# A change to a kernel

A Trainium2 kernel in Tile. Each change is traced through the code before it is run; then its result is given, and at the end why.

## The inputs

The reference program's inputs, by name, type and shape:

~~~text
x: float32 [32, 128, 256]
ctx_1024: float32 [32, 128, 256]
mask_BxS2_ik0: int32 [32, 128]
g_xattn: float32 [2]
g_ffn: float32 [2]
L0_xattn_W_Q: float32 [256, 256]
L0_xattn_b_Q: float32 [256]
L0_xattn_W_K: float32 [256, 256]
L0_xattn_b_K: float32 [256]
L0_xattn_W_V: float32 [256, 256]
L0_xattn_b_V: float32 [256]
L0_xattn_W_O: float32 [256, 256]
L0_xattn_b_O: float32 [256]
L0_ffn_router_w: float32 [256, 8]
L0_ffn_router_b: float32 [8]
L0_ffn_W1: float32 [8, 256, 1024]
L0_ffn_b1: float32 [8, 1024]
L0_ffn_W2: float32 [8, 1024, 256]
L0_ffn_b2: float32 [8, 256]
L1_xattn_Wq: float32 [256, 256]
L1_xattn_Wk: float32 [256, 256]
L1_xattn_Wv: float32 [256, 256]
L1_ffn_router_w: float32 [8, 256]
L1_ffn_w_gate: float32 [8, 512, 256]
L1_ffn_w_up: float32 [8, 512, 256]
L1_ffn_w_down: float32 [8, 256, 512]
~~~

## The kernel

This version passes the check below. Parts that the changes do not touch are left out, as marked.

~~~python
from contextlib import ExitStack
import numpy as np
import concourse.bass as bass
import concourse.bacc as bacc
import concourse.tile as tile
from concourse import mybir
from concourse.bass_utils import run_bass_kernel_spmd
from concourse.masks import make_identity
F32 = mybir.dt.float32
F32R = mybir.dt.float32r
F16 = mybir.dt.float16
BF = mybir.dt.bfloat16
I32 = mybir.dt.int32
U32 = mybir.dt.uint32
AF = mybir.ActivationFunctionType
ALU = mybir.AluOpType
AX = mybir.AxisListType
PSUM = bass.MemoryType.PSUM
DRAM = bass.MemoryType.DRAM
S = 128
D = 256
H = 16
E = 8
PSC = 32768.0
def bcast_rows(ap, n):
    return bass.AP(tensor=ap.tensor, offset=ap.offset, ap=[[0, n]] + [list(p) for p in ap.ap])
class Ctx:
    pass
def split_weight(nc, k, pool, tmp, w, name, scale=1.0):
    raw = tmp.tile([128, 2, D], F32, name="wraw")
    nc.sync.dma_start(out=raw, in_=w.rearrange("(k p) n -> p k n", p=128))
    hi = pool.tile([128, 2, D], F32R, name=name + "_hi")
    lo = pool.tile([128, 2, D], F32R, name=name + "_lo")
    nc.scalar.activation(hi, raw, AF.Copy, scale=scale)
    nc.vector.scalar_tensor_tensor(lo, raw, scale, hi.bitcast(F32), ALU.mult, ALU.subtract)
    return hi, lo
def mm3(nc, out, pairs, tail=None):
    n = len(pairs) * 3
    i = 0
    for (ah, al), (bh, bl) in pairs:
        for a, b in ((ah, bh), (al, bh), (ah, bl)):
            nc.tensor.matmul(out, a, b, start=(i == 0), stop=(i == n - 1 and tail is None))
# ... lines 43 to 71 stand in the diff
            bq = wp.tile([128, 2], F32, name="bq")
            bk = wp.tile([128, 2], F32, name="bk")
# ... lines 74 to 110 stand in the diff
                nc.sync.dma_start(
# ... lines 112 to 254 stand in the diff
    nc.sync.dma_start(out=k.rw, in_=A[f"L{layer}_router_w"].rearrange("(k p) e -> p k e", p=128))
    if layer == 0:
        k.rb = pool.tile([128, 2, E], F32, name="rb")
        for b in range(2):
            nc.sync.dma_start(out=k.rb[:, b, :], in_=bcast_rows(A["L0_router_b"], 128))
    k.base = pool.tile([128, E], F32, name=f"base{layer}")
    nc.vector.tensor_copy(k.base, k.eoff)
    k.gates = pool.tile([128, k.NB, 2], F32, name=f"gates{layer}")
    k.table = k.dram.tile([k.TBL, 1], I32, name=f"table{layer}")
# ... lines 264 to 307 stand in the diff
        ix[:, :, 0:2].unsqueeze(3).to_broadcast([128, 2, 2, E]),
        ALU.is_equal,
    )
    if layer == 0:
        ed = p.tile([128, 2], F32, name="ed")
        nc.vector.tensor_tensor(ed, mx[:, :, 1], mx[:, :, 0], ALU.subtract)
        nc.scalar.activation(ed, ed, AF.Exp)
        g0 = p.tile([128, 2], F32, name="g0")
        nc.vector.tensor_scalar(g0, ed, 1.0, None, ALU.add)
        nc.vector.reciprocal(g0, g0)
        nc.vector.tensor_scalar(gt[:, :, 0], g0, k.tgf[:, 0:1], None, ALU.mult)
        nc.vector.tensor_tensor(gt[:, :, 1], ed, gt[:, :, 0], ALU.mult)
    else:
        ab = p.tile([128, 2, E], F32, name="ab")
        nc.vector.scalar_tensor_tensor(ab, lg, -1.0, lg, ALU.mult, ALU.max)
        z = p.tile([128, 2, 2], F32, name="z")
        dd = p.tile([128, 2, 2, E], F32, name="dd")
        ff = p.tile([128, 2, 2, E], F32, name="ff")
        kk = p.tile([128, 2, 2, E], F32, name="kk")
        nc.vector.tensor_tensor(
            dd,
            mx[:, :, 0:2].unsqueeze(3).to_broadcast([128, 2, 2, E]),
            lg.unsqueeze(2).to_broadcast([128, 2, 2, E]),
            ALU.subtract,
        )
        nc.vector.tensor_tensor(
            ff,
            ab.unsqueeze(2).to_broadcast([128, 2, 2, E]),
            mx[:, :, 0:2].unsqueeze(3).to_broadcast([128, 2, 2, E]),
            ALU.max,
        )
        nc.vector.scalar_tensor_tensor(kk, ff, 0.02, dd, ALU.mult, ALU.is_ge)
        nc.vector.tensor_tensor(kk[:, :, 1, :], kk[:, :, 1, :], oh[:, :, 0, :], ALU.is_gt)
        ddc = p.tile([128, 2, 2, E], F32, name="ddc")
        nc.vector.tensor_scalar(ddc, dd, 0.0, None, ALU.max)
        nc.scalar.activation(ddc, ddc, AF.Exp, scale=-1.0)
        nc.vector.tensor_tensor(ddc, ddc, kk, ALU.mult)
# ... lines 345 to 362 stand in the diff
    nc.vector.tensor_copy(pos, pf.rearrange("p b c -> p (b c)"))
    for b in range(2):
        for c in range(2):
            nc.gpsimd.indirect_dma_start(
                out=k.table[:, :],
                out_offset=bass.IndirectOffsetOnAxis(ap=pos[:, 2 * b + c:2 * b + c + 1], axis=0),
                in_=k.ids[:, 2 * g + b, c:c + 1],
                in_offset=None,
            )
def blocks_table(tc, k, layer, p):
    nc = tc.nc
    NBLK = k.NBLK
    cnt = p.tile([1, E], I32, name="cnt")
    nc.vector.scalar_tensor_tensor(cnt, k.base[0:1, :], float(k.BLK - 1), k.eoff[0:1, :], ALU.add, ALU.subtract)
    nc.vector.tensor_single_scalar(cnt, cnt, k.SH, ALU.arith_shift_right)
    nb = p.tile([1, E], F32, name="nb")
    nc.vector.tensor_copy(nb, cnt)
    end = p.tile([1, E], F32, name="end")
    nc.vector.tensor_tensor_scan(end, k.one8, nb, 0.0, ALU.mult, ALU.add)
    cmp = p.tile([1, NBLK, E], F32, name="cmp")
    nc.vector.tensor_tensor(
        cmp,
        end.unsqueeze(1).to_broadcast([1, NBLK, E]),
        k.iotab[:, 0, :].unsqueeze(2).to_broadcast([1, NBLK, E]),
        ALU.is_le,
    )
    eb = p.tile([1, NBLK], F32, name="eb")
    nc.vector.tensor_reduce(eb, cmp, AX.X, ALU.add)
    nc.vector.tensor_tensor(cmp, cmp, nb.unsqueeze(1).to_broadcast([1, NBLK, E]), ALU.mult)
    fin = p.tile([1, NBLK], F32, name="fin")
    nc.vector.tensor_reduce(fin, cmp, AX.X, ALU.add)
    nc.vector.scalar_tensor_tensor(fin, fin, -float(k.BLK), k.iotab[:, 1, :], ALU.mult, ALU.add)
    k.bstart = p.tile([1, NBLK], I32, name="bstart")
    nc.vector.scalar_tensor_tensor(k.bstart, eb, float(k.T), fin, ALU.mult, ALU.add)
    k.bexp = p.tile([1, NBLK], I32, name="bexp")
    nc.vector.tensor_scalar(k.bexp, eb, float(E - 1), None, ALU.min)
def experts(tc, k, A, layer, xprev, xout):
    nc = tc.nc
    F = 1024 if layer == 0 else 512
    NF = F // 128
    NU = 8
    BLK, NBLK, NS = k.BLK, k.NBLK, k.BLK // 128
    ET = mybir.EngineType
    with ExitStack() as es:
        def pool(name, bufs, **kw):
            return es.enter_context(tc.tile_pool(name=f"m{layer}{name}", bufs=bufs, **kw))
# ... lines 409 to 412 left out
        xp = pool("x", 2)
        hp = pool("h", 2)
        yp = pool("y", 3)
        psx = pool("psx", 1, space=PSUM)
        psh = pool("psh", 4, space=PSUM)
        psy = pool("psy", 3, space=PSUM)
        blocks_table(tc, k, layer, bp)
        ybuf = k.dram.tile([k.T * 2, D], F32, name=f"ybuf{layer}")
        if layer == 0:
            wu = A["L0_W1"].rearrange("e (k p) f -> e p k f", p=128)
            wd = A["L0_W2"].rearrange("e (c p) d -> e p c d", p=128)
        else:
            wu = A["L1_W_GU"].rearrange("e (k p) f -> e p k f", p=128)
            wd = A["L1_W_D"].rearrange("e (c p) d -> e p c d", p=128)
        class Blk:
            pass
        st = {}
        def issue(i):
            if k.last is None:
# ... lines 432 to 435 left out
        def issue_block(i):
            q = st[i] = Blk()
            se = nc.sync.value_load(k.bexp[0:1, i:i + 1], min_val=0, max_val=E - 1)
            ss = nc.sync.value_load(k.bstart[0:1, i:i + 1], min_val=0, max_val=k.TBL - BLK)
            q.idt = ip.tile([128, NS], I32, name="idt")
            nc.sync.dma_start(out=q.idt, in_=k.table[bass.ds(ss, BLK), :].rearrange("(p s) o -> p (s o)", s=NS))
            if layer == 0:
                q.b1 = ip.tile([128, NF], F32, name="b1")
                nc.sync.dma_start(out=q.b1, in_=A["L0_b1p"][bass.ds(se, 1)].rearrange("e p c -> p (e c)"))
                q.b2 = ip.tile([128, D], F32, name="b2")
                nc.sync.dma_start(out=q.b2, in_=A["L0_b2"][bass.ds(se, 1)].to_broadcast([128, D]))
            q.w1 = wr.tile([128, 2, 1024], F32, name="w1")
            nc.sync.dma_start(out=q.w1, in_=wu[bass.ds(se, 1)].rearrange("e p k f -> p (e k) f"))
            q.w2 = wr.tile([128, NF, D], F32, name="w2")
            k.last = nc.sync.dma_start(out=q.w2, in_=wd[bass.ds(se, 1)].rearrange("e p k f -> p (e k) f")).ins
            q.xg = xp.tile([128, NS, D], F32, name="xg")
            for s in range(NS):
                nc.gpsimd.indirect_dma_start(
                    out=q.xg[:, s, :], out_offset=None, in_=k.xln[:, :],
                    in_offset=bass.IndirectOffsetOnAxis(ap=q.idt[:, s:s + 1], axis=0),
                )
        def split1(i, c):
            q = st[i]
# ... lines 459 to 461 left out
            fs = slice(c * 256, c * 256 + 256)
            nc.scalar.copy(q.w1h[:, :, fs], q.w1[:, :, fs])
            nc.vector.tensor_tensor(q.w1l[:, :, fs], q.w1[:, :, fs], q.w1h[:, :, fs].bitcast(F32), ALU.subtract)
        def split2(i, c):
            q = st[i]
            if c == 0:
                q.w2h = ws.tile([128, NF, D], F32R, name="w2h")
                q.w2l = ws.tile([128, NF, D], F32R, name="w2l")
            n = NF // 4
            fs = slice(c * n, c * n + n)
            nc.scalar.copy(q.w2h[:, fs, :], q.w2[:, fs, :])
            nc.vector.tensor_tensor(q.w2l[:, fs, :], q.w2[:, fs, :], q.w2h[:, fs, :].bitcast(F32), ALU.subtract)
        def xside(i):
            q = st[i]
            q.xh = xp.tile([128, 2, BLK], F32R, name="xh")
            q.xl = xp.tile([128, 2, BLK], F32R, name="xl")
            px = psx.tile([128, 2, BLK], F32, name="px")
            for s in range(NS):
                for j in range(2):
                    nc.tensor.transpose(px[:, j, s * 128:s * 128 + 128], q.xg[:, s, j * 128:j * 128 + 128], k.ident)
            nc.scalar.copy(q.xh, px)
            nc.vector.tensor_tensor(q.xl, px, q.xh.bitcast(F32), ALU.subtract)
        def up(i, c):
            q = st[i]
            if c == 0:
                q.hh = hp.tile([128, NF, BLK], F32R, name="hh")
                q.hl = hp.tile([128, NF, BLK], F32R, name="hl")
            ph = psh.tile([128, 2, BLK], F32, name="ph")
            for j in range(2):
                f = 2 * c + j
                fs = slice(f * 128, f * 128 + 128)
                mm3(nc, ph[:, j, :], [((q.w1h[:, d, fs], q.w1l[:, d, fs]), (q.xh[:, d, :], q.xl[:, d, :])) for d in range(2)])
            q.ph = ph
        def ev1(i, c):
            q = st[i]
            ph = q.ph
            if layer == 0:
                n = 2
                hf = hp.tile([128, n, BLK], F32, name="hf", bufs=3)
                for j in range(2):
                    nc.scalar.activation(hf[:, j, :], ph[:, j, :], AF.Relu, bias=q.b1[:, 2 * c + j:2 * c + j + 1])
            else:
                n = 1
                hf = hp.tile([128, n, BLK], F32, name="hf", bufs=3)
                sg = hp.tile([128, BLK], F32, name="sg")
                nc.scalar.activation(sg, ph[:, 0, :], AF.Silu)
                nc.vector.tensor_tensor(hf[:, 0, :], sg, ph[:, 1, :], ALU.mult)
            q.hf = getattr(q, "hf", {})
            q.hf[c] = hf
        def ev2(i, c):
            q = st[i]
            hf = q.hf.pop(c)
            n = NF // 4
            cs = slice(n * c, n * c + n)
            (nc.vector.tensor_copy if layer == 0 else nc.scalar.copy)(q.hh[:, cs, :], hf)
            nc.vector.tensor_tensor(q.hl[:, cs, :], hf, q.hh[:, cs, :].bitcast(F32), ALU.subtract)
        def down(i, s):
            q = st[i]
            if s == 0:
                q.py = []
                q.ys = yp.tile([128, NS, D], F32, name="ys")
            ss = slice(s * 128, s * 128 + 128)
            py = psy.tile([128, D], F32, name="py")
            q.py.append(py)
            mm3(nc, py, [((q.hh[:, f, ss], q.hl[:, f, ss]), (q.w2h[:, f, :], q.w2l[:, f, :])) for f in range(NF)])
        def store(i, s):
            q = st[i]
            if layer == 0:
                nc.vector.tensor_tensor(q.ys[:, s, :], q.py[s], q.b2, ALU.add)
            else:
                nc.scalar.copy(q.ys[:, s, :], q.py[s])
            ins = nc.gpsimd.indirect_dma_start(
                out=ybuf[:, :],
                out_offset=bass.IndirectOffsetOnAxis(ap=q.idt[:, s:s + 1], axis=0),
# ... lines 536 to 538 left out
            tc.declare_no_dep(ins, group=f"ysc{layer}", reason="the rows of two scatters are disjoint")
            tc.add_to_no_dep_group(f"ysc{layer}", ins)
# ... lines 541 to 546 left out
        with tc.manual_schedule(engines={ET.PE, ET.DVE, ET.Activation}):
            for i in range(NBLK + 1):
# ... lines 549 to 574 left out
                if prev:
                    del st[i - 1]
        cp = pool("c", 4)
        yv = ybuf.rearrange("(t c) d -> t c d", c=2)
        for bi in range(k.NB):
            ts = slice(bi * 128, bi * 128 + 128)
            yt = cp.tile([128, 2, D], F32, name="yt")
            nc.sync.dma_start(out=yt, in_=yv[ts])
            xt = cp.tile([128, D], F32, name="xt")
            nc.scalar.dma_start(out=xt, in_=xprev[bi])
            xo = cp.tile([128, D], F32, name="xo")
            nc.vector.scalar_tensor_tensor(xo, yt[:, 0, :], k.gates[:, bi, 0:1], xt, ALU.mult, ALU.add)
            nc.vector.scalar_tensor_tensor(xo, yt[:, 1, :], k.gates[:, bi, 1:2], xo, ALU.mult, ALU.add)
            nc.sync.dma_start(out=xout[bi], in_=xo)
def consts(tc, k, A, pool):
    nc = tc.nc
    k.T = k.NB * 128
# ... lines 592 to 595 left out
    k.pad = pool.tile([128, n // 128], I32, name="pad")
    nc.gpsimd.memset(k.pad, 2 * k.T)
    k.zrow = pool.tile([2, D], F32, name="zrow")
    nc.gpsimd.memset(k.zrow, 0.0)
    k.iota8 = pool.tile([128, E], F32, name="iota8")
    nc.gpsimd.iota(k.iota8, [[1, E]], base=0, channel_multiplier=0, allow_small_or_imprecise_dtypes=True)
    k.eoff = pool.tile([128, E], F32, name="eoff")
    nc.vector.tensor_scalar(k.eoff, k.iota8, float(k.T), None, ALU.mult)
    k.iotab = pool.tile([1, 2, k.NBLK], F32, name="iotab")
    nc.gpsimd.iota(k.iotab[:, 0, :], [[1, k.NBLK]], base=0, channel_multiplier=0, allow_small_or_imprecise_dtypes=True)
    nc.gpsimd.iota(k.iotab[:, 1, :], [[k.BLK, k.NBLK]], base=0, channel_multiplier=0, allow_small_or_imprecise_dtypes=True)
    k.one8 = pool.tile([1, E], F32, name="one8")
    nc.vector.memset(k.one8, 1.0)
    k.ids = pool.tile([128, k.NB, 2], I32, name="ids")
    nc.gpsimd.iota(k.ids, [[256, k.NB], [1, 2]], base=0, channel_multiplier=2)
    k.ones = pool.tile([128, 128], BF, name="ones")
    nc.vector.memset(k.ones, 1.0)
    k.utri = pool.tile([128, 128], BF, name="utri")
    nc.gpsimd.affine_select(out=k.utri, in_=k.ones, pattern=[[1, 128]], compare_op=ALU.is_gt, fill=0.0, base=0, channel_multiplier=-1)
    k.ident = pool.tile([128, 128], F32, name="ident")
    make_identity(nc, k.ident)
    k.mhalf = pool.tile([128, 4], F32, name="mhalf")
    nc.vector.memset(k.mhalf, -0.5)
    k.tgx = pool.tile([128, 2], F32, name="tgx")
    k.tgf = pool.tile([128, 2], F32, name="tgf")
    nc.sync.dma_start(out=k.tgx, in_=bcast_rows(A["g_xattn"], 128))
    nc.sync.dma_start(out=k.tgf, in_=bcast_rows(A["g_ffn"], 128))
    nc.scalar.activation(k.tgx, k.tgx, AF.Tanh)
    nc.scalar.activation(k.tgf, k.tgf, AF.Tanh)
    cs = pool.tile([128, 128], F32, name="cs")
    nc.vector.memset(cs, 625.0)
    k.causal = pool.tile([128, 128], F32, name="causal")
    nc.gpsimd.affine_select(out=k.causal, in_=cs, pattern=[[-1, 128]], compare_op=ALU.is_ge, fill=1250.0, base=0, channel_multiplier=1)
    k.negdiag = pool.tile([128, 128], F32R, name="negdiag")
    nc.vector.tensor_scalar(k.negdiag, k.ident, -1600000.0, None, ALU.mult)
def body(tc, A, out, NB):
    nc = tc.nc
    k = Ctx()
    k.NB = NB
    with ExitStack() as es:
        const = es.enter_context(tc.tile_pool(name="const", bufs=1))
        k.dram = es.enter_context(tc.tile_pool(name="dram", bufs=1, space=DRAM))
        consts(tc, k, A, const)
        x1 = k.dram.tile([NB, S, D], F32, name="x1d")
# ... lines 640 to 649 stand in the diff
    c = np.ascontiguousarray
    a = {
        "x": g["x"],
        "ctxT": g["ctx_1024"].reshape(-1, D).T,
        "mask": g["mask_BxS2_ik0"],
        "g_xattn": g["g_xattn"],
        "g_ffn": g["g_ffn"],
        "L0_router_w": g["L0_ffn_router_w"],
        "L0_router_b": g["L0_ffn_router_b"],
        "L0_W1": g["L0_ffn_W1"],
        "L0_b1p": g["L0_ffn_b1"].reshape(E, 8, 128).transpose(0, 2, 1),
        "L0_W2": g["L0_ffn_W2"],
        "L0_b2": g["L0_ffn_b2"],
        "L1_W_Q": g["L1_xattn_Wq"],
        "L1_W_K": g["L1_xattn_Wk"],
        "L1_W_V": g["L1_xattn_Wv"],
        "L1_router_w": g["L1_ffn_router_w"].T,
        "L1_W_GU": np.stack(
            [g["L1_ffn_w_gate"].reshape(E, 4, 128, D), g["L1_ffn_w_up"].reshape(E, 4, 128, D)], axis=2
        ).reshape(E, 1024, D).transpose(0, 2, 1),
        "L1_W_D": g["L1_ffn_w_down"].transpose(0, 2, 1),
    }
    for n in ("W_Q", "b_Q", "W_K", "b_K", "W_V", "b_V", "W_O", "b_O"):
        a["L0_" + n] = g["L0_xattn_" + n]
    return {n: c(v) for n, v in a.items()}
def kernel(**inputs):
    arrays = host(inputs)
    NB = arrays["x"].shape[0]
    nc = bacc.Bacc("TRN2", target_bir_lowering=False, num_devices=1)
    A = {
        n: nc.dram_tensor(n, v.shape, mybir.dt.from_np(v.dtype), kind="ExternalInput").ap()
        for n, v in arrays.items()
    }
    out = nc.dram_tensor("out", (NB, S, D), F32, kind="ExternalOutput").ap()
    with tile.TileContext(nc) as tc:
        body(tc, A, out, NB)
    r = run_bass_kernel_spmd(nc, [arrays], core_ids=[0])
    return r.results[0]["out"]
~~~

## The check

Each version is built for the chip and then run in the instruction-level simulator with its race detector on. The run must end, and the outputs must be finite and agree with the reference within bounds. A version can fail by a data race, a semaphore race, a deadlock, NaN or inf, wrong values, a read of memory that it has not written, or a refusal by the build. The simulator fills memory that was never written with NaN and refuses most reads of bytes that still belong to an earlier tile. Tile gives a tile its slot at its first write; tiles of one tag take their slots in the order in which the code first writes them, while other ready work may be reordered; a deadlock over slots is found when the kernel is built.

## Change 1, to the kernel above

~~~diff
--- before.py
+++ after.py
@@ -43,29 +43,32 @@
             i += 1
     if tail is not None:
         nc.tensor.matmul(out, tail[0], tail[1], start=False, stop=True)
-def attention(tc, k, A, layer, xin, xout, after):
+def attention(tc, k, A, layer, xin, xout):
     nc = tc.nc
     NB = k.NB
+    NG = NB // 2
+    ET = mybir.EngineType
+    pre = f"L{layer}_"
     with ExitStack() as es:
         def pool(name, bufs, **kw):
             return es.enter_context(tc.tile_pool(name=f"a{layer}{name}", bufs=bufs, **kw))
         wp = pool("w", 1)
-        pre = f"L{layer}_"
         with tc.tile_pool(name=f"a{layer}tmp", bufs=2) as tmp:
             wq = split_weight(nc, k, wp, tmp, A[pre + "W_Q"], "wq", 0.25)
             wk = split_weight(nc, k, wp, tmp, A[pre + "W_K"], "wk")
             wv = split_weight(nc, k, wp, tmp, A[pre + "W_V"], "wv")
             if layer == 0:
                 wo = split_weight(nc, k, wp, tmp, A[pre + "W_O"], "wo")
-        kin = pool("kin", 2)
-        vp = pool("v", 6)
-        xp = pool("x", 4)
+        cp = pool("c", 2)
+        kp = pool("k", 2)
+        vp = pool("v", 2)
+        xp = pool("x", 6)
         qp = pool("q", 2)
-        pp = pool("p", 2)
+        pp = pool("p", 3)
         sm = pool("s", 4)
         rp = pool("r", 2)
-        psj = pool("psj", 2, space=PSUM)
-        pss = pool("pss", 3, space=PSUM)
+        psj = pool("psj", 3, space=PSUM)
+        pss = pool("pss", 2, space=PSUM)
         pst = pool("pst", 2, space=PSUM)
         psv = pool("psv", 1, space=PSUM)
         if layer == 0:
@@ -74,37 +77,63 @@
             nc.sync.dma_start(out=bq, in_=A["L0_b_Q"].rearrange("(m p) -> p m", p=128))
             nc.sync.dma_start(out=bk, in_=A["L0_b_K"].rearrange("(m p) -> p m", p=128))
             nc.vector.tensor_scalar(bq, bq, 0.25, None, ALU.mult)
-            bv = wp.tile([128, D], F32, name="bv")
-            nc.sync.dma_start(out=bv, in_=bcast_rows(A["L0_b_V"], 128))
+            bv = wp.tile([128, 2], F32, name="bv")
+            nc.sync.dma_start(out=bv, in_=A["L0_b_V"].rearrange("(m p) -> p m", p=128))
+            bvh = wp.tile([128, 2, 128], F32R, name="bvh")
+            bvl = wp.tile([128, 2, 128], F32R, name="bvl")
+            bvb = bv.unsqueeze(2).to_broadcast([128, 2, 128])
+            nc.vector.tensor_copy(bvh, bvb)
+            nc.vector.tensor_tensor(bvl, bvb, bvh.bitcast(F32), ALU.subtract)
+            pb = psj.tile([128, 2, 256], F32, name="pj")
+            mm3(nc, pb[:, 0, :], [((bvh[:, j, :], bvl[:, j, :]), (wo[0][:, j, :], wo[1][:, j, :])) for j in range(2)])
             bo = wp.tile([128, D], F32, name="bo")
             nc.sync.dma_start(out=bo, in_=bcast_rows(A["L0_b_O"], 128))
+            nc.vector.tensor_tensor(bo, bo, pb[:, 0, :], ALU.add)
             nc.vector.tensor_scalar(bo, bo, k.tgx[:, 0:1], None, ALU.mult)
         kbds = []
         for i in range(2):
             t = wp.tile([128, 2, 2, H, S], F32R, name=f"kbd{i}")
-            nc.vector.memset(t.bitcast(F32), 0.0)
+            (nc.vector if i else nc.gpsimd).memset(t.bitcast(F32), 0.0)
             kbds.append(t)
         ctxT = A["ctxT"].rearrange("(k p) t -> p k t", p=128)
-        def kv_side(g):
-            kbd = kbds[g % 2]
-            raw = kin.tile([128, 2, 256], F32, name="craw")
-            nc.sync.dma_start(out=raw, in_=ctxT[:, :, g * 256:(g + 1) * 256])
-            ch = kin.tile([128, 2, 256], F32R, name="ch")
-            cl = kin.tile([128, 2, 256], F32R, name="cl")
-            nc.gpsimd.tensor_copy(ch, raw)
-            nc.gpsimd.tensor_tensor(cl, raw, ch.bitcast(F32), ALU.subtract)
-            pk = psj.tile([128, 2, 256], F32, name="pj")
+        G = [Ctx() for _ in range(NG)]
+        B = [Ctx() for _ in range(NB)]
+        C = [Ctx() for _ in range(4 * NB)]
+        def load_ctx(g):
+            q = G[g]
+            q.craw = cp.tile([128, 2, 256], F32, name="craw")
+            nc.sync.dma_start(out=q.craw, in_=ctxT[:, :, g * 256:(g + 1) * 256])
+            if layer == 1:
+                q.vm = cp.tile([128, 256], I32, name="vm", bufs=3)
+                nc.sync.dma_start(out=q.vm, in_=bcast_rows(A["mask"][2 * g:2 * g + 2].rearrange("b s -> (b s)"), 128))
+        def load_x(g):
+            for b in range(2):
+                n = B[2 * g + b]
+                n.x = xp.tile([128, D], F32, name="x")
+                nc.sync.dma_start(out=n.x, in_=xin[2 * g + b])
+        def ctx_split(g):
+            q = G[g]
+            q.ch = cp.tile([128, 2, 256], F32R, name="ch")
+            q.cl = cp.tile([128, 2, 256], F32R, name="cl")
+            nc.scalar.copy(q.ch, q.craw)
+            nc.gpsimd.tensor_tensor(q.cl, q.craw, q.ch.bitcast(F32), ALU.subtract)
+        def k_mm(g):
+            q = G[g]
+            q.pk = psj.tile([128, 2, 256], F32, name="pj")
             for m in range(2):
                 ms = slice(m * 128, m * 128 + 128)
-                mm3(nc, pk[:, m, :], [((wk[0][:, j, ms], wk[1][:, j, ms]), (ch[:, j, :], cl[:, j, :])) for j in range(2)])
-            khl = kin.tile([128, 2, 2, 256], F32R, name="khl")
+                mm3(nc, q.pk[:, m, :], [((wk[0][:, j, ms], wk[1][:, j, ms]), (q.ch[:, j, :], q.cl[:, j, :])) for j in range(2)])
+        def k_ev(g):
+            q = G[g]
+            kbd = kbds[g % 2]
+            khl = kp.tile([128, 2, 2, 256], F32R, name="khl")
             if layer == 0:
                 for m in range(2):
-                    nc.scalar.activation(khl[:, m, 0, :], pk[:, m, :], AF.Identity, bias=bk[:, m:m + 1])
-                    nc.vector.scalar_tensor_tensor(khl[:, m, 1, :], pk[:, m, :], bk[:, m:m + 1], khl[:, m, 0, :].bitcast(F32), ALU.add, ALU.subtract)
+                    nc.scalar.activation(khl[:, m, 0, :], q.pk[:, m, :], AF.Identity, bias=bk[:, m:m + 1])
+                    nc.vector.scalar_tensor_tensor(khl[:, m, 1, :], q.pk[:, m, :], bk[:, m:m + 1], khl[:, m, 0, :].bitcast(F32), ALU.add, ALU.subtract)
             else:
-                nc.scalar.copy(khl[:, :, 0, :], pk)
-                nc.vector.tensor_tensor(khl[:, :, 1, :], pk, khl[:, :, 0, :].bitcast(F32), ALU.subtract)
+                nc.scalar.copy(khl[:, :, 0, :], q.pk)
+                nc.vector.tensor_tensor(khl[:, :, 1, :], q.pk, khl[:, :, 0, :].bitcast(F32), ALU.subtract)
             for h in range(H):
                 m, j = divmod(h, 8)
                 r = slice(16 * j, 16 * j + 16)
@@ -112,143 +141,242 @@
                     out=kbd[r, :, :, h, :].bitcast(F32),
                     in_=khl[r, m, :, :].rearrange("p l (b s) -> p l b s", b=2).bitcast(F32),
                 )
-            vbs = []
-            for b in range(2):
-                pv = psj.tile([128, 2, 256], F32, name="pj")
-                bs = slice(b * 128, b * 128 + 128)
-                mm3(nc, pv[:, 0, :], [((ch[:, j, bs], cl[:, j, bs]), (wv[0][:, j, :], wv[1][:, j, :])) for j in range(2)])
-                v = vp.tile([128, D], F32, name="v", bufs=2)
-                if layer == 0:
-                    nc.vector.tensor_tensor(v, pv[:, 0, :], bv, ALU.add)
-                else:
-                    nc.scalar.copy(v, pv[:, 0, :])
-                vb = vp.tile([128, H, 49], BF, name="vb")
-                v3 = v.rearrange("p (h d) -> p h d", h=H)
-                r1 = vp.tile([128, H, 16], F32, name="r1", bufs=2)
-                r2 = vp.tile([128, H, 16], F32, name="r2", bufs=2)
-                nc.gpsimd.memset(vb[:, :, 48:49], 1.0)
-                nc.gpsimd.tensor_copy(vb[:, :, 0:16], v3)
-                nc.gpsimd.tensor_tensor(r1, v3, vb[:, :, 0:16], ALU.subtract)
-                nc.gpsimd.tensor_copy(vb[:, :, 16:32], r1)
-                nc.gpsimd.tensor_tensor(r2, r1, vb[:, :, 16:32], ALU.subtract)
-                nc.gpsimd.tensor_copy(vb[:, :, 32:48], r2)
-                vbs.append(vb)
-            return kbd, vbs
-        def q_side(g):
-            vm = None
-            if layer == 1:
-                vm = xp.tile([128, 256], I32, name="vm", bufs=2)
-                nc.scalar.dma_start(out=vm, in_=bcast_rows(A["mask"][2 * g:2 * g + 2].rearrange("b s -> (b s)"), 128))
-            xs, rs = [], xp.tile([128, 2], F32, name="rs")
-            mv = xp.tile([128, 2, 2], F32, name="mv")
-            for b in range(2):
-                x = xp.tile([128, D], F32, name="x")
-                nc.scalar.dma_start(out=x, in_=xin[g * 2 + b])
-                st = xp.tile([128, 6], F32, name="st")
-                nc.vector.bn_stats(st, x)
-                nc.vector.bn_aggr(mv[:, b, :], st)
-                xs.append(x)
+        def v_mm(n):
+            q = G[n // 2]
+            b = B[n]
+            bs = slice(n % 2 * 128, n % 2 * 128 + 128)
+            b.pv = psj.tile([128, 2, 256], F32, name="pj")
+            mm3(nc, b.pv[:, 0, :], [((q.ch[:, j, bs], q.cl[:, j, bs]), (wv[0][:, j, :], wv[1][:, j, :])) for j in range(2)])
+        def v_ev(n):
+            b = B[n]
+            b.vb = vp.tile([128, H, 49], BF, name="vb", bufs=6)
+            p3 = b.pv[:, 0, :].rearrange("p (h d) -> p h d", h=H)
+            r1 = vp.tile([128, H, 16], F32, name="r1")
+            nc.gpsimd.memset(b.vb[:, :, 48:49], 1.0)
+            nc.scalar.copy(b.vb[:, :, 0:16], p3)
+            nc.vector.tensor_tensor(r1, p3, b.vb[:, :, 0:16], ALU.subtract)
+            nc.scalar.copy(b.vb[:, :, 16:32], r1)
+            nc.gpsimd.tensor_tensor(b.vb[:, :, 32:48], r1, b.vb[:, :, 16:32], ALU.subtract)
+        def ln_stats(x, mv):
+            st = xp.tile([128, 6], F32, name="st")
+            nc.vector.bn_stats(st, x)
+            nc.vector.bn_aggr(mv, st)
+        def ln_rs(mv, rs):
             nc.vector.tensor_scalar(rs, mv[:, :, 1], 1e-5, None, ALU.add)
             nc.gpsimd.tensor_tensor(rs, rs, k.mhalf[:, 0:2], ALU.pow)
-            pt = psj.tile([128, 2, 256], F32, name="pj")
+        def x_stats(g):
+            q = G[g]
+            q.mv = xp.tile([128, 2, 2], F32, name="mv")
+            q.rs = xp.tile([128, 2], F32, name="rs")
             for b in range(2):
-                xn = xp.tile([128, D], F32, name="xn")
-                nc.vector.tensor_scalar(xn, xs[b], mv[:, b, 0:1], rs[:, b:b + 1], ALU.subtract, ALU.mult)
+                ln_stats(B[2 * g + b].x, q.mv[:, b, :])
+            ln_rs(q.mv, q.rs)
+        def x_norm(g):
+            q = G[g]
+            q.px = psj.tile([128, 2, 256], F32, name="pj")
+            for b in range(2):
+                n = B[2 * g + b]
+                xn = xp.tile([128, D], F32, name="xn", bufs=3)
+                nc.vector.tensor_scalar(xn, n.x, q.mv[:, b, 0:1], q.rs[:, b:b + 1], ALU.subtract, ALU.mult)
+                if layer == 0:
+                    n.xb = xp.tile([128, D], F32, name="xb")
+                    nc.gpsimd.tensor_tensor(n.xb, n.x, bo, ALU.add)
                 for j in range(2):
-                    nc.tensor.transpose(pt[:, j, b * 128:b * 128 + 128], xn[:, j * 128:j * 128 + 128], k.ident)
-            xh = qp.tile([128, 2, 256], F32R, name="xh")
-            xl = qp.tile([128, 2, 256], F32R, name="xl")
-            nc.scalar.copy(xh, pt)
-            nc.vector.tensor_tensor(xl, pt, xh.bitcast(F32), ALU.subtract)
-            pq = psj.tile([128, 2, 256], F32, name="pj")
+                    nc.tensor.transpose(q.px[:, j, b * 128:b * 128 + 128], xn[:, j * 128:j * 128 + 128], k.ident)
+        def x_ev(g):
+            q = G[g]
+            q.xh = qp.tile([128, 2, 256], F32R, name="xh")
+            q.xl = qp.tile([128, 2, 256], F32R, name="xl")
+            nc.scalar.copy(q.xh, q.px)
+            nc.vector.tensor_tensor(q.xl, q.px, q.xh.bitcast(F32), ALU.subtract)
+        def q_mm(g):
+            q = G[g]
+            q.pq = psj.tile([128, 2, 256], F32, name="pj")
             for m in range(2):
                 ms = slice(m * 128, m * 128 + 128)
-                mm3(nc, pq[:, m, :], [((wq[0][:, j, ms], wq[1][:, j, ms]), (xh[:, j, :], xl[:, j, :])) for j in range(2)])
-            qh = qp.tile([128, 2, 256], F32R, name="qh")
-            ql = qp.tile([128, 2, 256], F32R, name="ql")
+                mm3(nc, q.pq[:, m, :], [((wq[0][:, j, ms], wq[1][:, j, ms]), (q.xh[:, j, :], q.xl[:, j, :])) for j in range(2)])
+        def q_ev(g):
+            q = G[g]
+            q.qh = qp.tile([128, 2, 256], F32R, name="qh")
+            q.ql = qp.tile([128, 2, 256], F32R, name="ql")
             if layer == 0:
                 for m in range(2):
-                    nc.scalar.activation(qh[:, m, :], pq[:, m, :], AF.Identity, bias=bq[:, m:m + 1])
-                    nc.vector.scalar_tensor_tensor(ql[:, m, :], pq[:, m, :], bq[:, m:m + 1], qh[:, m, :].bitcast(F32), ALU.add, ALU.subtract)
+                    nc.scalar.activation(q.qh[:, m, :], q.pq[:, m, :], AF.Identity, bias=bq[:, m:m + 1])
+                    nc.vector.scalar_tensor_tensor(q.ql[:, m, :], q.pq[:, m, :], bq[:, m:m + 1], q.qh[:, m, :].bitcast(F32), ALU.add, ALU.subtract)
             else:
-                nc.scalar.copy(qh, pq)
-                nc.vector.tensor_tensor(ql, pq, qh.bitcast(F32), ALU.subtract)
-            return xs, qh, ql, vm
-        def batch(g, b, kvs, qs):
-            kbd, vbs = kvs
-            xs, qh, ql, vm = qs
-            bs = slice(b * 128, b * 128 + 128)
-            bi = g * 2 + b
-            vb = vbs[b]
-            P = pp.tile([128, H, S], F32, name="P")
-            ph = pp.tile([128, H, S], F16, name="ph")
-            pl = pp.tile([128, H, S], F16, name="pl")
-            att = pp.tile([128, H, 16], F32, name="att")
-            nm = sm.tile([128, H], F32, name="nm")
+                nc.scalar.copy(q.qh, q.pq)
+                nc.vector.tensor_tensor(q.ql, q.pq, q.qh.bitcast(F32), ALU.subtract)
+        def mask(n):
+            b = B[n]
+            b.mk = sm.tile([128, S], F32R, name="mk")
+            vm = G[n // 2].vm[:, n % 2 * 128:n % 2 * 128 + 128]
+            nc.vector.scalar_tensor_tensor(b.mk, vm, -625.0, k.causal, ALU.mult, ALU.add)
+        def score(j):
+            n, c = divmod(j, 4)
+            q, b, e = G[n // 2], B[n], C[j]
+            kbd = kbds[(n // 2) % 2]
+            i = n % 2
+            bs = slice(i * 128, i * 128 + 128)
+            hs = slice(4 * c, 4 * c + 4)
+            m = c // 2
+            e.s = pss.tile([128, 4, S], F32, name="s")
+            tail = None
             if layer == 1:
-                mk = sm.tile([128, S], F32R, name="mk")
-                nc.vector.scalar_tensor_tensor(mk, vm[:, bs], -625.0, k.causal, ALU.mult, ALU.add)
-            for c in range(4):
-                hs = slice(4 * c, 4 * c + 4)
-                m = c // 2
-                s = pss.tile([128, 4, S], F32, name="s")
-                tail = None
-                if layer == 1:
-                    mb = mk[:, :]
-                    mb = bass.AP(tensor=mb.tensor, offset=mb.offset, ap=[list(mb.ap[0]), [0, 4], [1, S]])
-                    tail = (k.negdiag, mb)
-                mm3(nc, s, [((qh[:, m, bs], ql[:, m, bs]), (kbd[:, 0, b, hs, :], kbd[:, 1, b, hs, :]))], tail)
-                nc.vector.tensor_reduce(nm[:, hs], s, AX.X, ALU.max, negate=True)
-                for h in range(4):
-                    nc.scalar.activation(P[:, 4 * c + h, :], s[:, h, :], AF.Exp, bias=nm[:, 4 * c + h:4 * c + h + 1])
-            for c in range(4):
-                hs = slice(4 * c, 4 * c + 4)
-                t = pst.tile([128, 4, S], F32, name="t")
-                for h in range(4):
-                    nc.tensor.transpose(t[:, h, :], P[:, 4 * c + h, :], k.ident)
-                nc.scalar.activation(ph[:, hs, :], t, AF.Copy, scale=PSC)
-                nc.vector.scalar_tensor_tensor(pl[:, hs, :], t, PSC, ph[:, hs, :], ALU.mult, ALU.subtract)
-            for c in range(2):
-                o = psv.tile([128, 8, 49], F32, name="o")
-                for h in range(8):
-                    hh = 8 * c + h
-                    nc.tensor.matmul(o[:, h, :], ph[:, hh, :], vb[:, hh, :], start=True, stop=False)
-                    nc.tensor.matmul(o[:, h, :], pl[:, hh, :], vb[:, hh, :], start=False, stop=True)
-                rz = sm.tile([128, 8], F32, name="rz")
-                nc.vector.reciprocal(rz, o[:, :, 48])
-                os = sm.tile([128, 8, 16], F32, name="os")
-                nc.vector.tensor_reduce(os, o[:, :, 0:48].rearrange("p h (t d) -> p h d t", t=3), AX.X, ALU.add)
-                nc.vector.tensor_tensor(att[:, 8 * c:8 * c + 8, :], os, rz.unsqueeze(2).to_broadcast([128, 8, 16]), ALU.mult)
-            a2 = att.rearrange("p h d -> p (h d)")
-            x1 = xp.tile([128, D], F32, name="x1")
+                tail = (k.negdiag, b.mk.unsqueeze(1).to_broadcast([128, 4, S]))
+            mm3(nc, e.s, [((q.qh[:, m, bs], q.ql[:, m, bs]), (kbd[:, 0, i, hs, :], kbd[:, 1, i, hs, :]))], tail)
+        def smax(j):
+            e = C[j]
+            e.nm = sm.tile([128, 4], F32, name="nm")
+            nc.vector.tensor_reduce(e.nm, e.s, AX.X, ALU.max, negate=True)
+        def sexp(j):
+            e = C[j]
+            e.P = pp.tile([128, 4, S], F32, name="P")
+            for h in range(4):
+                nc.scalar.activation(e.P[:, h, :], e.s[:, h, :], AF.Exp, bias=e.nm[:, h:h + 1])
+        def ptr(j):
+            e = C[j]
+            e.t = pst.tile([128, 4, S], F32, name="t")
+            for h in range(4):
+                nc.tensor.transpose(e.t[:, h, :], e.P[:, h, :], k.ident)
+        def phi(j):
+            e = C[j]
+            e.ph = pp.tile([128, 4, S], F16, name="ph")
+            nc.scalar.activation(e.ph, e.t, AF.Copy, scale=PSC)
+        def plo(j):
+            e = C[j]
+            e.pl = pp.tile([128, 4, S], F16, name="pl")
+            nc.vector.scalar_tensor_tensor(e.pl, e.t, PSC, e.ph, ALU.mult, ALU.subtract)
+        def pvmm(j):
+            n, c = divmod(j, 4)
+            b, e = B[n], C[j]
+            if c % 2 == 0:
+                b.o = psv.tile([128, 8, 49], F32, name="o")
+            for h in range(4):
+                hh = 4 * c + h
+                nc.tensor.matmul(b.o[:, hh % 8, :], e.ph[:, h, :], b.vb[:, hh, :], start=True, stop=False)
+                nc.tensor.matmul(b.o[:, hh % 8, :], e.pl[:, h, :], b.vb[:, hh, :], start=False, stop=True)
+        def comb(n, c):
+            b = B[n]
+            if c == 0:
+                b.att = xp.tile([128, H, 16], F32, name="att", bufs=3)
+            rz = sm.tile([128, 8], F32, name="rz")
+            os = sm.tile([128, 8, 49], F32, name="os")
+            t1 = sm.tile([128, 8, 16], F32, name="t1")
+            nc.scalar.copy(os, b.o)
+            nc.vector.reciprocal(rz, os[:, :, 48])
+            nc.gpsimd.tensor_tensor(t1, os[:, :, 0:16], os[:, :, 16:32], ALU.add)
+            nc.gpsimd.tensor_tensor(t1, t1, os[:, :, 32:48], ALU.add)
+            nc.gpsimd.tensor_tensor(b.att[:, 8 * c:8 * c + 8, :], t1, rz.unsqueeze(2).to_broadcast([128, 8, 16]), ALU.mult)
+        def o_tr(n):
+            b = B[n]
+            a2 = b.att.rearrange("p h d -> p (h d)")
+            b.pa = psj.tile([128, 2, 256], F32, name="pj")
+            for j in range(2):
+                nc.tensor.transpose(b.pa[:, j, 0:128], a2[:, j * 128:j * 128 + 128], k.ident)
+        def o_ev(n):
+            b = B[n]
+            b.ah = qp.tile([128, 2, S], F32R, name="ah")
+            b.al = qp.tile([128, 2, S], F32R, name="al")
+            nc.scalar.copy(b.ah, b.pa[:, :, 0:128])
+            nc.vector.tensor_tensor(b.al, b.pa[:, :, 0:128], b.ah.bitcast(F32), ALU.subtract)
+        def o_mm(n):
+            b = B[n]
+            b.po = psj.tile([128, 2, 256], F32, name="pj")
+            mm3(nc, b.po[:, 0, :], [((b.ah[:, j, :], b.al[:, j, :]), (wo[0][:, j, :], wo[1][:, j, :])) for j in range(2)])
+        def resid(n):
+            b, q = B[n], G[n // 2]
+            b.x1 = xp.tile([128, D], F32, name="x1", bufs=3)
             if layer == 0:
-                pt = psj.tile([128, 2, 256], F32, name="pj")
+                nc.vector.scalar_tensor_tensor(b.x1, b.po[:, 0, :], k.tgx[:, 0:1], b.xb, ALU.mult, ALU.add)
+            else:
+                nc.vector.scalar_tensor_tensor(b.x1, b.att.rearrange("p h d -> p (h d)"), k.tgx[:, 1:2], b.x, ALU.mult, ALU.add)
+            nc.sync.dma_start(out=xout[n], in_=b.x1)
+            if n % 2 == 0:
+                q.mv2 = xp.tile([128, 2, 2], F32, name="mv2", bufs=2)
+                q.rs2 = xp.tile([128, 2], F32, name="rs2", bufs=2)
+            ln_stats(b.x1, q.mv2[:, n % 2, :])
+            nc.vector.tensor_scalar(q.rs2[:, n % 2:n % 2 + 1], q.mv2[:, n % 2, 1:2], 1e-5, None, ALU.add)
+            nc.gpsimd.tensor_tensor(q.rs2[:, n % 2:n % 2 + 1], q.rs2[:, n % 2:n % 2 + 1], k.mhalf[:, 0:1], ALU.pow)
+        def norm2(n):
+            b, q = B[n], G[n // 2]
+            i = n % 2
+            b.xn2 = rp.tile([128, D], F32, name="xn2", bufs=3)
+            nc.vector.tensor_scalar(b.xn2, b.x1, q.mv2[:, i, 0:1], q.rs2[:, i:i + 1], ALU.subtract, ALU.mult)
+            nc.sync.dma_start(
+                out=k.xln[n * 256:(n + 1) * 256, :].rearrange("(p c) d -> p c d", c=2),
+                in_=b.xn2.unsqueeze(1).to_broadcast([128, 2, D]),
+            )
+        def r_tr(g):
+            q = G[g]
+            q.pr = psj.tile([128, 2, 2, 128], F32, name="pj")
+            for b in range(2):
                 for j in range(2):
-                    nc.tensor.transpose(pt[:, j, 0:128], a2[:, j * 128:j * 128 + 128], k.ident)
-                ah = qp.tile([128, 2, S], F32R, name="ah")
-                al = qp.tile([128, 2, S], F32R, name="al")
-                nc.scalar.copy(ah, pt[:, :, 0:128])
-                nc.vector.tensor_tensor(al, pt[:, :, 0:128], ah.bitcast(F32), ALU.subtract)
-                po = psj.tile([128, 2, 256], F32, name="pj")
-                mm3(nc, po[:, 0, :], [((ah[:, j, :], al[:, j, :]), (wo[0][:, j, :], wo[1][:, j, :])) for j in range(2)])
-                xb = xp.tile([128, D], F32, name="xb")
-                nc.gpsimd.tensor_tensor(xb, xs[b], bo, ALU.add)
-                nc.vector.scalar_tensor_tensor(x1, po[:, 0, :], k.tgx[:, 0:1], xb, ALU.mult, ALU.add)
-            else:
-                nc.vector.scalar_tensor_tensor(x1, a2, k.tgx[:, 1:2], xs[b], ALU.mult, ALU.add)
-            nc.sync.dma_start(out=xout[bi], in_=x1)
-            return x1
-        NG = NB // 2
-        kv = {0: kv_side(0)}
-        qs = {0: q_side(0)}
+                    nc.tensor.transpose(q.pr[:, b, j, :], B[2 * g + b].xn2[:, j * 128:j * 128 + 128], k.ident)
+        def r_ev(g):
+            q = G[g]
+            q.xt = rp.tile([128, 2, 2, 128], F32, name="rxt")
+            nc.scalar.copy(q.xt, q.pr)
+        ev = {}
+        def at(s, fn, *a):
+            ev.setdefault(s, []).append((fn, a))
         for g in range(NG):
-            if g + 1 < NG:
-                kv[g + 1] = kv_side(g + 1)
-                qs[g + 1] = q_side(g + 1)
-            x1s = [batch(g, b, kv[g], qs[g]) for b in range(2)]
-            if after is not None:
-                router_scores(tc, k, layer, rp, psj, g, x1s)
-            del kv[g], qs[g]
+            s = 8 * (g - 1)
+            at(s - 6, load_ctx, g)
+            at(s - 4, load_x, g)
+            at(s, ctx_split, g)
+            at(s + 1, k_mm, g)
+            at(s + 2, k_ev, g)
+            at(s + 2, v_mm, 2 * g)
+            at(s + 3, v_ev, 2 * g)
+            at(s + 4, v_mm, 2 * g + 1)
+            at(s + 5, v_ev, 2 * g + 1)
+            at(s + 1, x_stats, g)
+            at(s + 3, x_norm, g)
+            at(s + 4, x_ev, g)
+            at(s + 5, q_mm, g)
+            at(s + 6, q_ev, g)
+            if layer == 1:
+                at(s + 6, mask, 2 * g)
+                at(s + 7, mask, 2 * g + 1)
+            for b in range(2):
+                n = 2 * g + b
+                s1 = 4 * n + 7
+                if layer == 0:
+                    at(s1, o_tr, n)
+                    at(s1 + 1, o_ev, n)
+                    at(s1 + 2, o_mm, n)
+                    s1 += 3
+                at(s1, resid, n)
+                at(s1 + 1, norm2, n)
+            s1 += 2
+            at(s1, r_tr, g)
+            at(s1 + 1, r_ev, g)
+            at(s1 + 2, router_logits, tc, k, layer, rp, psj, G[g], g)
+            at(s1 + 3, router_top, tc, k, layer, rp, psj, G[g], g)
+            at(s1 + 4, router_rank, tc, k, layer, rp, psj, G[g], g)
+            at(s1 + 5, router_place, tc, k, layer, rp, psj, G[g], g)
+        evac = (k_ev, v_ev, x_ev, q_ev, o_ev, resid, r_ev, router_top, router_place)
+        NJ = 4 * NB
+        with tc.manual_schedule():
+            for s in range(min(ev), max(ev) + 1):
+                if 0 <= s - 3 < NJ:
+                    plo(s - 3)
+                if 0 <= s - 1 < NJ:
+                    sexp(s - 1)
+                if 0 <= s < NJ:
+                    score(s)
+                if 0 <= s - 2 < NJ:
+                    ptr(s - 2)
+                    phi(s - 2)
+                if 0 <= s < NJ:
+                    smax(s)
+                todo = sorted(ev.get(s, []), key=lambda x: x[0] not in evac)
+                for fn, a in todo:
+                    fn(*a)
+                if 0 <= s - 3 < NJ:
+                    pvmm(s - 3)
+                    if (s - 3) % 2 == 1:
+                        comb((s - 3) // 4, (s - 3) % 4 // 2)
 def router_setup(tc, k, A, layer, pool):
     nc = tc.nc
     k.rw = pool.tile([128, 2, E], F32, name=f"rw{layer}")
@@ -264,44 +392,26 @@
     nc.sync.dma_start(out=k.table.rearrange("(p n) o -> p (n o)", p=128), in_=k.pad)
     k.xln = k.dram.tile([2 * k.T + 2, D], F32, name=f"xln{layer}")
     nc.sync.dma_start(out=k.xln[2 * k.T:2 * k.T + 2, :], in_=k.zrow)
-def router_scores(tc, k, layer, p, ps, g, x1s):
-    nc = tc.nc
-    mv = p.tile([128, 2, 2], F32, name="rmv")
-    rs = p.tile([128, 2], F32, name="rrs")
-    for b in range(2):
-        st = p.tile([128, 6], F32, name="rst")
-        nc.vector.bn_stats(st, x1s[b])
-        nc.vector.bn_aggr(mv[:, b, :], st)
-    nc.vector.tensor_scalar(rs, mv[:, :, 1], 1e-5, None, ALU.add)
-    nc.gpsimd.tensor_tensor(rs, rs, k.mhalf[:, 0:2], ALU.pow)
-    pt = ps.tile([128, 2, 2, 128], F32, name="pj")
-    for b in range(2):
-        xn = p.tile([128, D], F32, name="rxn")
-        nc.vector.tensor_scalar(xn, x1s[b], mv[:, b, 0:1], rs[:, b:b + 1], ALU.subtract, ALU.mult)
-        nc.scalar.dma_start(
-            out=k.xln[(2 * g + b) * 256:(2 * g + b + 1) * 256, :].rearrange("(p c) d -> p c d", c=2),
-            in_=xn.unsqueeze(1).to_broadcast([128, 2, D]),
-        )
-        for j in range(2):
-            nc.tensor.transpose(pt[:, b, j, :], xn[:, j * 128:j * 128 + 128], k.ident)
-    xt = p.tile([128, 2, 2, 128], F32, name="rxt")
-    nc.scalar.copy(xt, pt)
-    pl = ps.tile([128, 6, E], F32, name="pj", padded_shape=[128, 64, E])
+def router_logits(tc, k, layer, p, ps, q, g):
+    nc = tc.nc
+    q.pl = ps.tile([128, 2, E], F32, name="pj", padded_shape=[128, 64, E])
     for b in range(2):
         for j in range(2):
-            nc.tensor.matmul(pl[:, b, :], xt[:, b, j, :], k.rw[:, j, :], start=(j == 0), stop=(j == 1))
+            nc.tensor.matmul(q.pl[:, b, :], q.xt[:, b, j, :], k.rw[:, j, :], start=(j == 0), stop=(j == 1))
+def router_top(tc, k, layer, p, ps, q, g):
+    nc = tc.nc
     lg = p.tile([128, 2, E], F32, name="lg")
     if layer == 0:
-        nc.vector.tensor_tensor(lg, pl[:, 0:2, :], k.rb, ALU.add)
+        nc.vector.tensor_tensor(lg, q.pl[:, 0:2, :], k.rb, ALU.add)
     else:
-        nc.vector.tensor_copy(lg, pl[:, 0:2, :])
+        nc.vector.tensor_copy(lg, q.pl[:, 0:2, :])
     mx = p.tile([128, 2, E], F32, name="mx")
     ix = p.tile([128, 2, E], U32, name="ix")
     for b in range(2):
         nc.vector.max(out=mx[:, b, :], in_=lg[:, b, :])
         nc.vector.max_index(ix[:, b, :], mx[:, b, :], lg[:, b, :])
     gt = k.gates[:, 2 * g:2 * g + 2, :]
-    oh = p.tile([128, 2, 2, E], BF, name="oh")
+    oh = q.oh = p.tile([128, 2, 2, E], BF, name="oh")
     nc.vector.tensor_tensor(
         oh,
         k.iota8[:, :].unsqueeze(1).unsqueeze(1).to_broadcast([128, 2, 2, E]),
@@ -345,18 +455,24 @@
         nc.vector.tensor_reduce(z, ddc, AX.X, ALU.add)
         nc.vector.reciprocal(z, z)
         nc.vector.tensor_scalar(gt, z, k.tgf[:, 1:2], None, ALU.mult)
-    cc = p.tile([128, 2, E], BF, name="cc")
+    cc = q.cc = p.tile([128, 2, E], BF, name="cc")
     nc.vector.tensor_tensor(cc, oh[:, :, 0, :], oh[:, :, 1, :], ALU.add)
-    nc.tensor.matmul(pl[:, 2, :], k.utri, cc[:, 0, :], start=True, stop=True)
-    nc.tensor.matmul(pl[:, 3, :], k.utri, cc[:, 1, :], start=True, stop=False)
-    nc.tensor.matmul(pl[:, 3, :], k.ones, cc[:, 0, :], start=False, stop=True)
-    nc.tensor.matmul(pl[:, 4, :], k.ones, cc[:, 0, :], start=True, stop=False)
-    nc.tensor.matmul(pl[:, 4, :], k.ones, cc[:, 1, :], start=False, stop=True)
+def router_rank(tc, k, layer, p, ps, q, g):
+    nc = tc.nc
+    cc = q.cc
+    pr = q.pk2 = ps.tile([128, 3, E], F32, name="pj", padded_shape=[128, 64, E])
+    nc.tensor.matmul(pr[:, 0, :], k.utri, cc[:, 0, :], start=True, stop=True)
+    nc.tensor.matmul(pr[:, 1, :], k.utri, cc[:, 1, :], start=True, stop=False)
+    nc.tensor.matmul(pr[:, 1, :], k.ones, cc[:, 0, :], start=False, stop=True)
+    nc.tensor.matmul(pr[:, 2, :], k.ones, cc[:, 0, :], start=True, stop=False)
+    nc.tensor.matmul(pr[:, 2, :], k.ones, cc[:, 1, :], start=False, stop=True)
+def router_place(tc, k, layer, p, ps, q, g):
+    nc = tc.nc
     pe = p.tile([128, 2, E], F32, name="pe")
-    nc.vector.tensor_tensor(pe, pl[:, 2:4, :], k.base.unsqueeze(1).to_broadcast([128, 2, E]), ALU.add)
-    nc.vector.tensor_tensor(k.base, k.base, pl[:, 4, :], ALU.add)
+    nc.vector.tensor_tensor(pe, q.pk2[:, 0:2, :], k.base.unsqueeze(1).to_broadcast([128, 2, E]), ALU.add)
+    nc.vector.tensor_tensor(k.base, k.base, q.pk2[:, 2, :], ALU.add)
     pm = p.tile([128, 2, 2, E], F32, name="pm")
-    nc.vector.tensor_tensor(pm, oh, pe.unsqueeze(2).to_broadcast([128, 2, 2, E]), ALU.mult)
+    nc.vector.tensor_tensor(pm, q.oh, pe.unsqueeze(2).to_broadcast([128, 2, 2, E]), ALU.mult)
     pf = p.tile([128, 2, 2], F32, name="pf")
     nc.vector.tensor_reduce(pf, pm, AX.X, ALU.add)
     pos = p.tile([128, 4], I32, name="pos")
@@ -640,10 +756,10 @@
         x2 = k.dram.tile([NB, S, D], F32, name="x2d")
         x3 = k.dram.tile([NB, S, D], F32, name="x3d")
         router_setup(tc, k, A, 0, const)
-        attention(tc, k, A, 0, A["x"], x1, True)
+        attention(tc, k, A, 0, A["x"], x1)
         experts(tc, k, A, 0, x1, x2)
         router_setup(tc, k, A, 1, const)
-        attention(tc, k, A, 1, x2, x3, True)
+        attention(tc, k, A, 1, x2, x3)
         experts(tc, k, A, 1, x3, out)
 def host(inputs):
     g = {n: np.asarray(v) for n, v in inputs.items()}
~~~

### Trace

1. Hunks in diff order.
- Signature and pools: `after` dropped; pools c, k, v, x(6), q, p(3), s(4), r; PSUM psj 3, pss 2, pst 2, psv 1.
- Layer 0 biases: `bv` becomes `[128, 2]`, with new `bvh`, `bvl`, `pb`; `bo` absorbs bv·Wo.
- `kbds`: the memset of index 0 moves to gpsimd.
- `kv_side`, `q_side` and `batch` become small stage functions on `G`, `B`, `C`.
- The `at` table and step loop run under `tc.manual_schedule()`.
- The router splits into logits, top, rank and place; rank gets its own `pj` tile `pk2`.
- `body`: two calls lose an argument.

2. PSUM space. 3+2+2+1 = 8 banks. `pj` is 2·256·4 = 2048 B. The router tiles are padded to 64·8·4 = 2048 B. `s` and `t` are 2048 B and `o` is 8·49·4 = 1568 B. All fit one bank each.

3. SBUF, layer 0, in KiB: w 64+16+2+1 = 83, c 12, k 8, v 11.2, x about 21.5, q 20, p 12, s about 8.5, r about 8, constants about 6. The sum is near 191. Layer 1 adds vm 3 and mk 2 but drops wo, xb, ah and al. The Trainium skill's SBUF page gives about 208 KiB usable. There is room.

4. Bias folding. Is dropping `bv` from V legitimate? Attention is divided by column 48, the sum of the same weights, so a constant row added to V comes out as itself. `bv[p, j]` is b_V[128j+p] and `wo[0][:, j, :]` holds rows 128j+p. With `bvh` broadcast over 128 columns, `mm3` puts bv·Wo on every output row. `bo` adds it, then is multiplied by `tgx`. `resid` computes po·tgx + (x + bo). The algebra holds. `pb[:, 0, :]` is written before it is read; the other half is not read.

5. Producers against consumers, with s = 8(g-1). For g = 0: load_ctx -14, load_x -12, ctx_split -8, k_mm -7, k_ev -6, v_mm(0) -6, v_ev(0) -5, v_mm(1) -4, v_ev(1) -3, x_stats -7, x_norm -5, x_ev -4, q_mm -3, q_ev -2, masks -2 and -1. score(0) is at 0, so every input is written earlier. For n = 0, comb runs at 4 and 6 and `o_tr` (or layer 1 `resid`) at 7. Layer 0 then runs o_ev 8, o_mm 9, resid 10, norm2 11. For n = 1, norm2 is at 15 and `r_tr` at 16. Router stages take 18 to 21. In layer 1 norm2(1) is at 12 and r_tr at 13.

6. Could the sort on `evac` put a consumer before its producer in one step? Each dependent pair is at least one step apart: k_mm/k_ev, v_mm/v_ev, o_mm/resid, logits/top, rank/place. For the `pj` tag, the sort only moves reads of old tiles ahead of new allocations.

7. The `pj` tag, three slots, layer 0, steps mod 8. Writers: 0 r_tr; 1 k_mm, o_mm; 2 v_mm, logits; 3 x_norm, o_tr; 4 v_mm, rank; 5 q_mm, o_mm; 7 o_tr. Each is read one step later by a function in `evac`: r_ev, k_ev, resid, v_ev, router_top, x_ev, o_ev, router_place, q_ev. At step 2 the step 1 tiles are evacuated first, then two are written. No new tile needs a reader that comes later in code. Layer 1 has writers 1 k_mm, rank; 2; 3; 4; 5 q_mm, r_tr; 7 logits, which is lighter.

8. Score pipeline slots. `s` has 2: score(j) needs sexp(j-2), at step j-1. `t` has 2: ptr(j) at step j+2 needs plo(j-2) at j+1. `P` has 3: sexp(j) at j+1 needs ptr(j-3) at j-1. `ph` has 3: phi(j) at j+2 needs pvmm(j-3) at j. `pl` at j+3 needs the same. `nm` has 4 and lives one step. `o` has 1: pvmm(2) at step 5 follows comb(0, 0) at the end of step 4; pvmm(4) at 7 follows comb(0, 1) at 6. All are released earlier.

9. Longer-lived tags. Is `x` with six slots short in layer 1, where `resid` still reads `b.x`? load_x(g) runs at 8g-12. x(2g+1) reuses x(2g-5), read by resid at 4(2g-5)+7 = 8g-13, one step earlier. For g = 3 the load is at 12 and resid(1) at 11. It closes with one step to spare. `xb` is written at 8g-5 and its old reader is at 8g-10. `vb`, 6: write at 8g-5, old read at 8g-18. `qh`, 2: write at 8g-2, old score read at 8g-9. `vm`, 3: write at 8g-14, old mask at 8g-25. `mk`, 4: write at 8g-2, old score at 8g-13. `xn2`, 3: xn2(3) written at 23 and xn2(0) read at 16. `oh` and `cc`, 2: at most two steps of life. `att`, `x1`, `mv2`, `rs2`, `ah` are shorter than their rotation.

10. `kbds[g % 2]`. k_ev(g) writes at 8g-6; the group g-2 scores end at 8g-9. Off-diagonal zeros come from the one memset and the DMAs write only the same head rows, so reuse keeps them zero. The gpsimd memset is to SBUF, with Tile's dependency to the DMAs.

11. Accumulation. In `pvmm` each head does start=True then start=False before the next start. The PSUM page says start clears bits and not data, so finished heads keep their values. Rank groups also finish one by one, and logits no longer share a tile with rank. comb's `os` copy reads 8·49 columns, filled by the c even and c odd calls through `hh % 8`.

12. Operand legality. Does gpsimd touch PSUM? Its compute inputs in `attention` are craw/ch, r1/vb, n.x/bo, os/t1/rz, rs/mhalf and rs2/mhalf, all SBUF; `comb` reads `b.o` through `nc.scalar.copy` first. `v_ev` reads `p3` on Scalar and Vector with one PSUM operand each. Vector SBUF pairs start at partition 0. The mask tail is the same stride-0 pattern as before. Three bf16 parts of V are formed as before; the last is rounded straight into `vb[:, :, 32:48]`.

13. Router. `pe` adds `pk2[:, 0:2, :]` to `k.base` before `k.base` grows by `pk2[:, 2, :]`. The indices match old columns 2:4 and 4. Groups are placed 8 steps apart in order.

14. End of loop. Layer 0's last event is 8(NG-1)+21 = 8NG+13; the last pvmm is at NJ+2 = 8NG+2. `range(min(ev), max(ev) + 1)` covers both, so `xout`, `xln`, gates and table are complete. The sync queue issues loads, kbd copies and stores in code order, each waiting only on earlier code.

15. Open point: `G`, `B`, `C` keep references where old code had `del kv[g], qs[g]`. Releases are generated per tile from its accessors, so a held Python name adds no access. `manual_schedule()` without `engines` is not printed and is not guessed at.

16. Weighing. No fault was found. The riskiest access is the six-slot `x` in layer 1, closed by `at(s - 4, load_x, g)` coming one step after `resid` of the tile it replaces. The forecast is a pass, with residual doubt over slot release under a full manual order.

Verdict before the run: it passes the check (chance of passing: 84 in 100).

### Result

The version passed the check.

## Why change 1 passed

A near version deadlocked:

~~~text
DeadlockException: Deadlock detected!
Tile pj_1334 (needed by I-1339, InstMatmult from kernel.py::185) is waiting for a slot of tag 'pj' (without tag= or offset=, a tile's tag is its name) of pool 'a0psj' (bufs=3); all of that tag's slots are held by pj_1213, pj_1317, pj_1327.
If the tiles on a line above must be live at the same time, raise bufs= for their tag or give some of them another tag.
  line 798, in kernel: with tile.TileContext(nc) as tc:
~~~

From that version to this one:

~~~diff
--- before.py
+++ after.py
@@ -329,6 +329,6 @@
             at(s + 2, v_mm, 2 * g)
             at(s + 3, v_ev, 2 * g)
-            at(s + 3, v_mm, 2 * g + 1)
-            at(s + 4, v_ev, 2 * g + 1)
+            at(s + 4, v_mm, 2 * g + 1)
+            at(s + 5, v_ev, 2 * g + 1)
             at(s + 1, x_stats, g)
             at(s + 3, x_norm, g)
@@ -356,4 +356,5 @@
             at(s1 + 4, router_rank, tc, k, layer, rp, psj, G[g], g)
             at(s1 + 5, router_place, tc, k, layer, rp, psj, G[g], g)
+        evac = (k_ev, v_ev, x_ev, q_ev, o_ev, resid, r_ev, router_top, router_place)
         NJ = 4 * NB
         with tc.manual_schedule():
@@ -370,5 +371,5 @@
                 if 0 <= s < NJ:
                     smax(s)
-                todo = ev.get(s, [])
+                todo = sorted(ev.get(s, []), key=lambda x: x[0] not in evac)
                 for fn, a in todo:
                     fn(*a)
@@ -394,5 +395,5 @@
 def router_logits(tc, k, layer, p, ps, q, g):
     nc = tc.nc
-    q.pl = ps.tile([128, 6, E], F32, name="pj", padded_shape=[128, 64, E])
+    q.pl = ps.tile([128, 2, E], F32, name="pj", padded_shape=[128, 64, E])
     for b in range(2):
         for j in range(2):
@@ -459,15 +460,16 @@
 def router_rank(tc, k, layer, p, ps, q, g):
     nc = tc.nc
-    pl, cc = q.pl, q.cc
-    nc.tensor.matmul(pl[:, 2, :], k.utri, cc[:, 0, :], start=True, stop=True)
-    nc.tensor.matmul(pl[:, 3, :], k.utri, cc[:, 1, :], start=True, stop=False)
-    nc.tensor.matmul(pl[:, 3, :], k.ones, cc[:, 0, :], start=False, stop=True)
-    nc.tensor.matmul(pl[:, 4, :], k.ones, cc[:, 0, :], start=True, stop=False)
-    nc.tensor.matmul(pl[:, 4, :], k.ones, cc[:, 1, :], start=False, stop=True)
+    cc = q.cc
+    pr = q.pk2 = ps.tile([128, 3, E], F32, name="pj", padded_shape=[128, 64, E])
+    nc.tensor.matmul(pr[:, 0, :], k.utri, cc[:, 0, :], start=True, stop=True)
+    nc.tensor.matmul(pr[:, 1, :], k.utri, cc[:, 1, :], start=True, stop=False)
+    nc.tensor.matmul(pr[:, 1, :], k.ones, cc[:, 0, :], start=False, stop=True)
+    nc.tensor.matmul(pr[:, 2, :], k.ones, cc[:, 0, :], start=True, stop=False)
+    nc.tensor.matmul(pr[:, 2, :], k.ones, cc[:, 1, :], start=False, stop=True)
 def router_place(tc, k, layer, p, ps, q, g):
     nc = tc.nc
     pe = p.tile([128, 2, E], F32, name="pe")
-    nc.vector.tensor_tensor(pe, q.pl[:, 2:4, :], k.base.unsqueeze(1).to_broadcast([128, 2, E]), ALU.add)
-    nc.vector.tensor_tensor(k.base, k.base, q.pl[:, 4, :], ALU.add)
+    nc.vector.tensor_tensor(pe, q.pk2[:, 0:2, :], k.base.unsqueeze(1).to_broadcast([128, 2, E]), ALU.add)
+    nc.vector.tensor_tensor(k.base, k.base, q.pk2[:, 2, :], ALU.add)
     pm = p.tile([128, 2, 2, E], F32, name="pm")
     nc.vector.tensor_tensor(pm, q.oh, pe.unsqueeze(2).to_broadcast([128, 2, 2, E]), ALU.mult)
~~~

The tight spot is tag `pj`, with three slots in `psj`. In layer 0 each step writes at most two `pj` tiles. Step 19 writes `o_tr(3)` and `x_norm(3)`; step 20 writes `router_rank` and `v_mm(7)`. Each tile's reader runs one step later, and `sorted(..., key=lambda x: x[0] not in evac)` puts those readers first.

In the near version `q.pl` lived from `router_logits` to `router_place`, for group 0 steps 18 to 21, because rank wrote into it too. By its order, step 19 then writes `o_tr(3)`, `v_mm(7)` and `x_norm(3)` while `q.pl` stays held: four tiles for three slots. The PE stream in manual order reaches `router_rank` only after those transposes, so `router_place` never frees the slot. The other two slots stay held as well: on Scalar, `o_ev(3)` and `v_ev(7)` come in step 20 after `phi(18)`, which needs `ptr(18)`, and that stands behind the same transposes on the PE.

Counting lines from the hunk headers puts `kernel.py::185` on the transpose of `x_norm`. The holders are then likely `q.pl` (`pj_1213`), `pa` of `o_tr(3)` and `pv` of `v_mm(7)`; the message gives only ids.

This version gives rank its own tile `q.pk2`, so `router_top` frees the logits tile, and moves the second `v_mm` to `s + 4`. Which edit alone would suffice is not run. The deciding rule, slots held until the last accessor (here the last reader), is the release rule of step 15 and fits the message.

On a chip. No chip run of this version is shown, and a pass in the simulator leaves that open.

The trace in hindsight. The forecast was right. Step 7 decided it: its table of `pj` writers and one-step readers recounts correctly, and it notes that evacuation comes first. Step 16 calls the six-slot `x` the "riskiest access"; the near version broke on `pj` instead, which step 7 had closed. Step 9's margin for `x` recounts: load at 8g-12, resid at 8g-13. Step 15 left `manual_schedule()` without `engines` open, since its behaviour is not printed; the pass settles that doubt about slot release for this build only.

To carry over. When stages are placed by hand on a step table, count for each step the tiles of a shared PSUM tag from first write to last reader, including those of older groups, and check that readers precede new writes in code order. A tile written in two stages far apart holds its slot across all the steps between.
